# A change to a kernel

A Trainium2 kernel in raw Bass. Each change is traced through the code before it is run; then its result is given, and at the end why.

## The inputs

From the reference program:

~~~python
kernel_name = 'mk_adaln_d1_jaxref_r4_47b42b'
~~~

The reference program's inputs, by name, type and shape:

~~~text
L0_attn_input_: float32 [4, 512, 512]
L0_attn_in_proj_w: float32 [3136, 512]
L0_attn_conv1d_weight: float32 [2048, 1, 4]
L0_attn_conv1d_bias: float32 [2048]
L0_attn_z_bias: float32 [1024]
L0_attn_D: float32 [64]
L0_attn_out_proj_w: float32 [512, 1024]
L0_ffn_weight: float32 [512, 512]
L0_ffn_bias: float32 [512]
L0_c: float32 [4, 512]
L0_wmod: float32 [512, 3072]
~~~

## The kernel

This version passes the check below. Parts that the changes do not touch are left out, as marked.

~~~python
from contextlib import ExitStack
import concourse.bass as bass
from concourse import mybir
F32 = mybir.dt.float32
F32R = mybir.dt.float32r
ALU = mybir.AluOpType
ACT = mybir.ActivationFunctionType
P = 128
NB, L, D = 4, 512, 512
DI, NG, NS, NH = 1024, 8, 64, 64
HD = DI // NH
HG = NH // NG
KC = D // P
Q = 64
NC = L // Q
GP = NG // 2
U_TOK = 2 * Q
UPS = L // U_TOK
STEPS = GP * NB
# ... lines 20 to 26 stand in the diff
         (-0.905764919, 0.557237858),
         (-0.367799115, 0.925383539),
# ... lines 29 to 35 stand in the diff
    def n(self, per_step, off):
        return self.gp * (4 * per_step) + (per_step * self.b + off)
# ... lines 38 to 44 left out
def wait(eng, sem, count):
    if not isinstance(count, int) or count > 0:
        eng.wait_ge(sem, count)
class Shared:
    pass
def overlaid(nc, ctx, name, shape):
    with nc.sbuf_tensor(name, shape, F32R) as early:
# ... lines 52 to 54 left out
def adaln_kernel(nc, x, w_in, conv_w, conv_b, z_bias, d_skip, w_out, w_ffn, b_ffn, cond, w_mod, out):
    with ExitStack() as ctx:
        s = Shared()
        def sb(name, shape, dt=F32):
            return ctx.enter_context(nc.sbuf_tensor(name, shape, dt))
        s.bank = [ctx.enter_context(nc.psum_tensor(f"bank{i}", [P, 512], F32)) for i in range(6)]
        s.pair = ctx.enter_context(nc.psum_tensor("pair", [P, 2, 512], F32))
        s.bank += [s.pair[:, 0, :], s.pair[:, 1, :]]
        s.A, s.DB, s.XT, s.GB = (s.bank[4], s.bank[5], s.bank[0]), s.bank[1], s.bank[2], s.bank[3]
        s.ident = sb("ident", [P, P])
        s.mod_t = sb("mod_t", [P, 4, KC, NB])
        s.h_hi = sb("h_hi", [P, NB, KC, L], F32R)
        s.h_lo, h_place = overlaid(nc, ctx, "h_lo", [P, NB, KC, L])
# ... lines 68 to 73 left out
        s.ones = sb("ones", [P, P])
# ... lines 75 to 90 stand in the diff
        start = first_part(nc, s, ctx, x, w_in, conv_w, conv_b, z_bias, d_skip, cond, w_mod)
        main = main_part(nc, s, ctx, start, x, w_in, w_out, w_ffn, b_ffn)
        tail = tail_part(nc, s, ctx, main, x, out)
        with nc.Block() as block:
            @block.sync
            def _(sp):
# ... lines 97 to 99 left out
            def _(pe):
# ... lines 101 to 103 left out
            def _(act):
# ... lines 105 to 114 left out
def early_tail(nc, s, ctx):
    def sb(name, shape, dt=F32):
        return ctx.enter_context(nc.sbuf_tensor("t_" + name, shape, dt))
    def sem(name):
        return ctx.enter_context(nc.semaphore("t_" + name))
    with nc.sbuf_tensor("chain", [P, 2, 5, L], F32) as s.chain:
# ... lines 121 to 138 left out
def first_part(nc, s, outer, x, w_in, conv_w, conv_b, z_bias, d_skip, cond, w_mod):
    def sem(name):
# ... lines 141 to 147 stand in the diff
    grow = kept("grow", [2 * NB * KC, P])
    gs, ga = kept("gs", [P, 2, NB, KC]), kept("ga", [P, 2, NB, KC])
    with ExitStack() as ctx:
        def sb(name, shape, dt=F32):
            return ctx.enter_context(nc.sbuf_tensor("p_" + name, shape, dt))
# ... lines 153 to 168 stand in the diff
    zero_sc = sem("zero_sc")
    gate_abs, gate_v, gate_pe, gate_ready = sem("gate_abs"), sem("gate_v"), sem("gate_pe"), sem("gate_ready")
    ln_bn, ln_st, ln_eps, ln_rs, ln_n = sem("ln_bn"), sem("ln_st"), sem("ln_eps"), sem("ln_rs"), sem("ln_n")
    t_pe, h_act = sem("t_pe"), sem("h_act")
    h_lo = [sem("h_lo_pool"), sem("h_lo_dve")]
    wa_pe, wa_act, wa_dve, gpc_half = sem("wa_pe"), sem("wa_act"), sem("wa_dve"), sem("gpc_half")
    wt_pe, w_act, w_pool = sem("wt_pe"), sem("w_act"), sem("w_pool")
# ... lines 176 to 188 stand in the diff
    LOW_ON_DVE = (5, 7)
# ... lines 190 to 220 left out
    def sync(sp):
# ... lines 222 to 271 left out
        load_weights(4)
# ... lines 273 to 291 stand in the diff
        sp.wait_ge(d_dd[pb], 16)
# ... lines 293 to 299 stand in the diff
        pool.wait_ge(konst, 2)
# ... lines 301 to 334 stand in the diff
            b, k = n // KC, n % KC
            pool.wait_ge(h_act, n + 1)
            pool.tensor_tensor(s.h_lo[:, b, k, :], hf_of(n), s.h_hi[:, b, k, :].bitcast(F32),
                               ALU.subtract).then_inc(h_lo[0], 1)
# ... lines 339 to 345 left out
        def weights(n):
            t, w = W_TILE[n // 2], slice(2 * (n % 2), 2 * (n % 2) + 2)
# ... lines 348 to 357 stand in the diff
            low_part(n)
# ... lines 359 to 365 left out
        roots(4)
# ... lines 367 to 374 stand in the diff
        dve.wait_ge(x_ready(i), 16 * (i // 8 + 1))
# ... lines 376 to 378 left out
    def vector(dve, convolve, silu):
        for i, (first, _) in enumerate(LOG1P):
            ins = dve.memset(root[:, i:i + 1], first)
# ... lines 382 to 391 stand in the diff
                                 op0=ALU.add, op1=ALU.mult).then_inc(cond_step, 1)
        dve.wait_ge(cond_step, 3)
        dve.wait_ge(zero_sc, 1)
        dve.tensor_scalar(scT[:, :, 0:NB], MOD[:, 0:KC * NB].rearrange("p (k b) -> p k b", k=KC),
                          0.5, None, ALU.mult).then_inc(cond_step, 1)
# ... lines 397 to 400 left out
        def normalize(i):
            dve.wait_ge(ln_rs, rooted(i))
            if i >= 4:
                dve.wait_ge(t_pe, i - 3)
            dve.tensor_scalar(xn_of(i), x_of(i), mv[:, i, 0:1], rstd[:, i, 1:2],
                              ALU.subtract, ALU.mult).then_inc(ln_n, 1)
        def low_part(n):
            b, k = n // KC, n % KC
            dve.wait_ge(h_act, n + 1)
            dve.tensor_tensor(s.h_lo[:, b, k, :], hf_of(n), s.h_hi[:, b, k, :].bitcast(F32),
                              ALU.subtract).then_inc(h_lo[1], 1)
# ... lines 412 to 439 left out
        dve.tensor_scalar(s.gpc[:, :, :], s.gpc[:, :, :], 0.5, None, ALU.mult).then_inc(gpc_half, 1)
        statistics(dve, 14)
        statistics(dve, 15)
# ... lines 443 to 452 stand in the diff
        convolve(2)
# ... lines 454 to 473 left out
    def factors(dve, pb, these):
        e, pl = s.chain[:, pb, 1, :], s.chain[:, pb, 3, :]
# ... lines 476 to 481 left out
    def finish_times(dve, pb):
        dt, e, pl = (s.chain[:, pb, i, :] for i in (0, 1, 3))
        chained(dve, pb, 5)
        dve.tensor_tensor(dt, pl, dt, ALU.add).then_inc(a_v[pb], 1)
        chained(dve, pb, 6)
        dve.tensor_scalar(e, dt, DT_MAX, -1.0, ALU.min, ALU.mult).then_inc(a_v[pb], 1)
# ... lines 488 to 513 stand in the diff
    def end_copy(act, pb):
        act.wait_ge(we_pe, pb + 1)
        for i in range(UPS):
# ... lines 517 to 525 left out
    def squares(act, pb, these):
# ... lines 527 to 533 left out
    def scalar(act, linear, tanh):
        act.wait_ge(d_c, 16)
        act.activation(th4[:, :], c4[:, :], ACT.Tanh, scale=0.5).then_inc(cond_step, 1)
        def make_h(n):
# ... lines 538 to 540 left out
            scale, bias = s.mod_t[:, 0, k, b:b + 1], s.mod_t[:, 1, k, b:b + 1]
# ... lines 542 to 545 left out
        def weights(n):
# ... lines 547 to 550 left out
            if n >= 2:
                act.wait_ge(w_pool, n - 1)
            act.activation(wst[:, hh, :], w_bank(n), ACT.Copy).then_inc(w_act, 1)
        def copy_rows(late):
# ... lines 555 to 564 stand in the diff
        for n in range(4):
# ... lines 566 to 601 left out
    def gate_rows(act):
        softplus_inputs(act, 1)
        act.wait_ge(gate_pe, 1)
        act.activation(grow[:, :], MOD[0:2 * NB * KC, 0:P], ACT.Copy).then_inc(gate_ready, 1)
        squares(act, 1, range(0, 2))
    def end_turn(pe, pb):
        pe.wait_ge(a_act[pb], B_WE)
# ... lines 609 to 614 stand in the diff
        for k in range(KC if late else 2):
            ins = pe.transpose(dst[:, k * P:(k + 1) * P], row[:, late, k * P:(k + 1) * P], s.ident[:, :])
        ins.then_inc(mod_pe, 1)
    def dt_inputs(pe, pb, q):
# ... lines 619 to 621 left out
        first = 64 - 64 * q
# ... lines 623 to 636 left out
    def tensor(pe, project):
# ... lines 638 to 658 left out
        def turn(i):
# ... lines 660 to 663 left out
            if i == 8:
                pe.wait_ge(h_act, 8)
# ... lines 666 to 671 stand in the diff
                    pe.wait_ge(h_act, n - 5)
                ins = pe.transpose(hb(n)[:, (i % 4) * P:(i % 4 + 1) * P], xn_of(i)[:, k * P:(k + 1) * P], s.ident[:, :])
# ... lines 674 to 729 left out
        late_sections(1)
# ... lines 731 to 736 stand in the diff
        dt_inputs(pe, 1, 0)
        project(3, 0)
        project(3, 1)
# ... lines 740 to 747 stand in the diff
    start.weights_ready = lambda t: 2 * W_TILE.index(t) + 2
    return start
def tile_order():
# ... lines 751 to 755 left out
    order, at, end = list(pre), {}, {}
# ... lines 757 to 763 left out
        end[len(order)] = slot
# ... lines 765 to 776 left out
NWP, NWO, NWF = 12 * (GP - 1), 16, 8
OUT_UNIT = 50
def piece_at(slot):
    gp, r = slot // 64, slot % 64
# ... lines 781 to 791 left out
def main_part(nc, s, outer, start, x, w_in, w_out, w_ffn, b_ffn):
    with ExitStack() as ctx:
        def sb(name, shape, dt=F32):
            return ctx.enter_context(nc.sbuf_tensor("m_" + name, shape, dt))
        def sem(name):
            return outer.enter_context(nc.semaphore("m_" + name))
        m_ = Shared()
# ... lines 799 to 803 left out
        ea, y1 = sb("ea", [P, 2, 2, L]), sb("y1", [P, 2, 2, L])
        M = sb("M", [P, 2, 2, HG * Q])
# ... lines 806 to 808 left out
        S, S1 = sb("S", [P, 4, HG * HD]), sb("S1", [P, 2, HG * HD])
        t1 = sb("t1", [P, 2, L])
        s.Xp = Xp
        A, DB, XT, GB, YS = s.A, s.DB, s.XT, s.GB, s.pair
        cd_ready = [sem(f"cd_ready{i}") for i in range(2)]
        rl_ready, ea_ready, wraw_ready = ([sem(f"{n}{i}") for i in range(2)] for n in ("rl_ready", "ea_ready", "wraw_ready"))
# ... lines 815 to 822 stand in the diff
        w_pe, w_copied, w_lo_done = sem("w_pe"), sem("w_copied"), sem("w_lo_done")
        ones_ready = sem("ones_ready")
        LAST = STEPS - 1
# ... lines 826 to 833 stand in the diff
            first = (u % UPS) * U_TOK + c * Q
            return slice(first, first + Q)
# ... lines 836 to 847 left out
        def low_of(i):
# ... lines 849 to 851 left out
            return s.h_lo[:, (i - NWP) // 8, half, rows_of(i)]
# ... lines 853 to 860 stand in the diff
            cd_v = s.cd_d.rearrange("i (g q h) n -> i q g h n", g=GP, q=2)
            w_x = w_in[0:DI, :].rearrange("(g q p) d -> g q p d", q=2, p=P)
            w_bc = w_in[DI:2 * DI, :].rearrange("(o g p) d -> o g p d", o=2, p=P)
            w_z = w_in[2 * DI:3 * DI, :].rearrange("(g q p) d -> g q p d", q=2, p=P)
# ... lines 865 to 877 stand in the diff
                    sp.dma_start(ea[:, n % 2, q, :], for_heads).then_inc(ea_ready[n % 2], 16)
            def load_skips(n):
                wait(sp, t1_done, 2 * n)
# ... lines 881 to 883 left out
            def load_weights(gp, i):
                t = W_ORDER[i]
                src = w_x[gp, t] if t < 2 else w_bc[t - 2, gp] if t < 4 else w_z[gp, t - 4]
# ... lines 887 to 891 left out
            def load_last_weights(j):
# ... lines 893 to 895 left out
                if hh < 2:
                    src = w_out[r * P:(r + 1) * P, hh * D:(hh + 1) * D]
                else:
                    src = w_ffn[r * P:(r + 1) * P, :]
                    sp.wait_ge(w_pe, NWP + 4 if r < 2 else NWP)
                sp.dma_start(raw_of(j), src).then_inc(s.raw_ready[j], 16)
            def store(n):
                sp.wait_ge(y_out, 2 * n + 2)
                sp.dma_start(y_v[n // NB][:, :, n % NB * L:(n % NB + 1) * L], t1[:, :, :]).then_inc(y_stored, 16)
            def load_chunk_decays(pb):
                for q in range(2):
# ... lines 907 to 916 stand in the diff
            start.store_gates(sp)
            for v in range(-2, NU):
                n, i = v // UPS, v % UPS
                if v >= 0 and i == 0:
                    if n > 0:
                        store(n - 1)
# ... lines 923 to 935 stand in the diff
                    start.store_skips(sp, 1)
                if v == 4 or (v > 2 and i == 2 and n < LAST):
                    load_skips(v // UPS + (v != 4))
# ... lines 939 to 954 left out
                if v == 61:
                    sp.wait_ge(in_done, len(TILES))
                    load_tail_y(nc, s, sp, 0, 2)
# ... lines 958 to 964 stand in the diff
                load_gate(s, sp, 1, b)
        def store_last(sp):
            y_v = s.y_d.rearrange("(g q p) t -> g p q t", q=2, p=P)
            sp.wait_ge(y_out, 2 * STEPS)
            sp.dma_start(y_v[GP - 1][:, :, (NB - 1) * L:NB * L], t1[:, :, :]).then_inc(y_stored, 16)
        def tensor(pe, tail):
            def project(k, part):
                n, t = TILES[k]
                if part == 0:
# ... lines 974 to 981 left out
                    wait(pe, silu_done, k - 2)
                for m in range(6 * part, 6 * part + 6):
                    kc, w, h = m // 3, (s.w_hi, s.w_hi, s.w_lo)[m % 3], (s.h_hi, s.h_lo, s.h_hi)[m % 3]
# ... lines 985 to 995 stand in the diff
                    pe.wait_ge(silu_done, TILE_NO[n, 1] + 1)
                wait(pe, xp_done, u)
# ... lines 998 to 1072 left out
            for v in range(-2, NU):
                u = v + 2
                for sl in range(4):
# ... lines 1076 to 1081 left out
                    if sl == 0:
# ... lines 1083 to 1085 left out
                        if 0 <= v + 1 < NU:
# ... lines 1087 to 1096 stand in the diff
                    if sl == 1 and u < NU:
                        if slot >= 1 and piece_at(slot - 1) is not None:
                            pe.wait_ge(w_copied, piece_at(slot - 1) + 1)
# ... lines 1100 to 1102 left out
                    if v >= 0 and piece_at(slot) is not None:
                        if sl == 3:
                            pe.wait_ge(xp_done, u + 1)
                        weights(piece_at(slot))
# ... lines 1107 to 1112 stand in the diff
                        alpha()
        def scalar(act, tail):
            def linear(k):
# ... lines 1116 to 1119 left out
                scale, bias = (s.gpc[:, gp, o + KS - 1:o + KS], s.gpc[:, gp, o + KS:o + KS + 1]) if t < 4 else (0.5, s.gpc[:, gp, 16 + t:17 + t])
                act.activation(cv[:, k % 3, :], A[k % 3][:, :], ACT.Identity, scale=scale, bias=bias).then_inc(lin_done, 1)
            def tanh(k):
                if TILES[k][1] < 4:
                    act.wait_ge(conv_done, CONVS[k + 1])
# ... lines 1125 to 1134 stand in the diff
                wait(act, xw_done, u - 1)
                out = Xp[:, u % 2, :, :].rearrange("p (j e) (m d) -> p j (e m) d", e=2, d=HD)[:, :, 0:4:3, :]
                act.activation(out, XT[:, 0:2 * P].rearrange("p (j e d) -> p j e d", e=2, d=HD), ACT.Copy).then_inc(xp_done, 1)
# ... lines 1138 to 1160 left out
            for v in range(-2, NU):
                u = v + 2
                for sl in range(4):
# ... lines 1164 to 1172 left out
                    if (v, sl) == (0, 3):
                        start.squares(act, 1, range(4, 5))
                    if (v, sl) == (2, 1):
# ... lines 1176 to 1188 stand in the diff
                    if sl == 3 and v in SIGN_AT:
# ... lines 1190 to 1195 left out
        def vector(dve, tail):
# ... lines 1197 to 1208 left out
            def silu(k):
# ... lines 1210 to 1216 left out
                if t == 3 and n >= 2:
                    dve.wait_ge(yo_done, UPS * (n - 1))
                if t >= 4:
                    wait(dve, y_out, 2 * n)
                    dve.wait_ge(start.a_pe, 2)
# ... lines 1222 to 1233 stand in the diff
                dve.wait_ge(yo_done, u + 1)
                dve.wait_ge(g_done, min(u + 2, NU))
                first = 1 if i == 0 else 0
                dst, scale = (v[:, n % 2, :, tok(u)].rearrange("p q (c s) -> p c q s", c=2) for v in (y1, ea))
# ... lines 1238 to 1265 left out
            for v in range(-2, NU):
                for sl in range(4):
# ... lines 1268 to 1272 left out
                    if (v, sl) == (-1, 1):
                        start.skips(dve, 0)
                    if sl == 1 and 0 <= v + 1 < NU:
                        update(v + 1, 0)
# ... lines 1277 to 1282 stand in the diff
                    for k in due(slot, SILU_LAG):
# ... lines 1284 to 1288 left out
                    if (v, sl) == (0, 2):
                        start.factors(dve, 1, range(2, 3))
                    if (v, sl) == (0, 3):
                        start.factors(dve, 1, range(3, 5))
# ... lines 1293 to 1300 stand in the diff
                        signs(SIGN_AT[v - 1])
                    if (v, sl) == (NU - 1, 0):
                        tail.residual(dve, Step(0, 0))
        def close(dve):
# ... lines 1305 to 1309 left out
            dve.tensor_tensor(t1[:, :, :], t1[:, :, :], gate[:, :, :], ALU.mult).then_inc(y_out, 2)
        def gpsimd(pool, tail):
            def weigh(u):
# ... lines 1313 to 1320 stand in the diff
                pool.tensor_tensor(Xw[:, :, :].rearrange("p q (j e d) -> p (q j) e d", e=2, d=HD), src, w, ALU.mult).then_inc(xw_done, 1)
            def fade(u, c):
                n, b, gp = u // UPS, u // UPS % NB, u // (UPS * NB)
# ... lines 1324 to 1343 left out
            def gate_out(n, q):
# ... lines 1345 to 1347 left out
                pool.tensor_tensor(t1[:, q, :], t1[:, q, :], gate[:, q, :], ALU.mult).then_inc(y_out, 1)
            def split(i):
                if i >= NWP + NWO:
                    return
# ... lines 1352 to 1359 stand in the diff
                if v >= 4 and m == 0:
                    sum_up(done, 1)
                if 0 <= v + 1 < NU:
# ... lines 1363 to 1373 left out
                    gate_out(done, 1)
# ... lines 1375 to 1380 stand in the diff
                    if v == 61:
                        pool.wait_ge(w_pe, NWP + NWO + 4)
                    tail.low_y(pool, Step(0, v - 60))
        m_.store_last, m_.close = store_last, close
        m_.sync, m_.tensor, m_.scalar, m_.vector, m_.gpsimd = sync, tensor, scalar, vector, gpsimd
# ... lines 1386 to 1394 left out
def tail_part(nc, s, ctx, main, x, out):
    def sb(name, shape, dt=F32):
        return ctx.enter_context(nc.sbuf_tensor("t_" + name, shape, dt))
    def sem(name):
        return ctx.enter_context(nc.semaphore("t_" + name))
    KI, TT = DI // P, L // P
    hf, h_hi = sb("hf", [P, 2, KC, P]), sb("h_hi", [P, 2, KC, P], F32R)
    h_lo = sb("h_lo", [P, 2, KC, P], F32R)
    f1, o, small = sb("f1", [P, 2, D]), sb("o", [P, 2, D]), sb("small", [P, D])
    xn, _ = sb("xn", [P, 2, D]), sb("rest", [P, D])
# ... lines 1405 to 1411 left out
    konst, gb_read, scaled = sem("konst"), sem("gb_read"), sem("scaled")
    yhi_done, ylo_done, op_done = sem("yhi_done"), sem("ylo_done"), sem("op_done")
    gated, x2_done, bn_done, st_done, eps_done, pw_done, rs_done, xn_done = (
        sem(n) for n in ("gated", "x2_done", "bn_done", "st_done", "eps_done", "pw_done", "rs_done", "xn_done"))
    tr_done, hf_done, hhi_done, hlo_done, ffn_done, f1_done, res_done, o_done = (
        sem(n) for n in ("tr_done", "hf_done", "hhi_done", "hlo_done", "ffn_done", "f1_done", "res_done", "o_done"))
# ... lines 1418 to 1461 left out
        def normalize(st):
            wait(act, tr_done, st.n(1, -1))
            if is_first(st):
                act.wait_ge(main.silu_done, len(TILES))
            act.wait_ge(pw_done, st.n(1, 1))
            act.activation(rstd[:, st.b % 2, 2:3], down[:, st.b % 2:st.b % 2 + 1], ACT.Copy,
                           scale=rstd[:, st.b % 2, 1:2]).then_inc(rs_done, 1)
            act.wait_ge(rs_done, st.n(1, 1))
            act.activation(xn[:, st.b % 2, :], x2[:, st.b, :], ACT.Identity, scale=rstd[:, st.b % 2, 1:2],
                           bias=rstd[:, st.b % 2, 2:3]).then_inc(xn_done, 1)
# ... lines 1472 to 1506 left out
    def gpsimd(pool):
        def shift(b):
            pool.wait_ge(s.d_gb[b], 16)
            if b == 0:
                pool.wait_ge(main.w_copied, NWP + NWO + NWF)
            pool.tensor_tensor(gbias[:, b, :], s.gb[:, b, :], s.bias, ALU.mult).then_inc(gb_read, 1)
        def root(st):
            pool.wait_ge(eps_done, 2 * st.n(1, 1))
            pool.tensor_tensor(rstd[:, st.b % 2, 1:2], rstd[:, st.b % 2, 0:1], half[:, :], ALU.pow).then_inc(pw_done, 1)
        def step(st):
            if not is_last(st):
                root(st.next())
            if four_more(st):
                low_y(pool, ahead(st, 4))
            pool.wait_ge(gb_read, min(st.gp + 1, NB))
            pool.wait_ge(x2_done, st.n(1, 1))
            wait(pool, o_done, st.n(1, -1))
            if is_first(st):
                pool.wait_ge(main.yo_done, NU)
            pool.tensor_tensor(f1[:, st.b % 2, :], x2[:, st.b, :], gbias[:, st.gp, :], ALU.add).then_inc(res_done, 1)
            if st.b == 2 and st.gp < NB - 1:
                shift(st.gp + 1)
        pool.wait_ge(main.silu_done, len(TILES))
        pool.memset(half[:, :], -0.5).then_inc(konst, 1)
        pool.wait_ge(konst, 1)
        low_y(pool, ahead(FIRST, 2))
        root(FIRST)
        pool.wait_ge(s.d_bias, 16)
        shift(0)
        low_y(pool, ahead(FIRST, 3))
        run(step)
        total(pool, ahead(LAST, -1))
# ... lines 1539 to 1613 left out
        st, i = Step(n // TT, n % TT), n % 2
# ... lines 1615 to 1625 left out
    def tensor(pe):
        def turn(st):
            i = st.b % 2
            pe.wait_ge(xn_done, st.n(1, 1))
# ... lines 1630 to 1637 stand in the diff
        def linear(st):
# ... lines 1639 to 1688 left out
~~~

## The check

Each version is built for the chip and then run in the instruction-level simulator with its race detector on. The run must end, and the outputs must be finite and agree with the reference within bounds. A version can fail by a data race, a semaphore race, a deadlock, NaN or inf, wrong values, a read of memory that it has not written, or a refusal by the build. The simulator fills memory that was never written with NaN and refuses most reads of bytes that still belong to an earlier tile.

## Change 1, to the kernel above

~~~diff
--- before.py
+++ after.py
@@ -20,7 +20,6 @@
 NU = STEPS * UPS
 NT = 6
 KS = 4
-BIG = 16384.0
 DT_MAX = 87.0
 LOG1P_SCALE = 0.555573130
 LOG1P = [(-1.229345721, 0.078472854),
@@ -29,7 +28,6 @@
          (0.201126769, 0.726498473),
          (0.597938332, 0.203757772)]
 EPS = 1e-5
-R_NEG, R_POS, R_ALL = 64, 80, 84
 class Step:
     def __init__(self, gp, b):
         self.gp, self.b = gp, b
@@ -75,16 +73,17 @@
         s.y_d = nc.dram_tensor("y_scratch", (NG * P, NB * L), F32).ap()
         s.ea_d = nc.dram_tensor("ea_scratch", (NB * NH, L), F32).ap()
         s.dd_d = nc.dram_tensor("dd_scratch", (NB * NH, L), F32).ap()
-        s.a_d = nc.dram_tensor("a_scratch", (2, NB * NH, L), F32).ap()
+        s.a_d = nc.dram_tensor("a_scratch", (NB * GP, NC, 2 * HG * Q), F32).ap()
         s.cd_d = nc.dram_tensor("cd_scratch", (2, NH, 2 * NC), F32).ap()
         s.g_d = nc.dram_tensor("gate_scratch", (2, NB, D), F32).ap()
         s.w_hi, late = overlaid(nc, ctx, "w_hi", [P, NT, KC, P])
         s.ga, s.bias, s.alpha = late[:, 0:4, :, :].rearrange("p b k n -> p b (k n)"), *(
             late[:, 4 + i, :, :].rearrange("p k n -> p (k n)") for i in range(2))
-        with nc.sbuf_tensor("R", [R_ALL, 2, 2, HG * Q], F32R) as s.R:
+        with nc.sbuf_tensor("sums", [P, 2, 2, HG * Q], F32) as s.T:
             pass
         s.gb = sb("gb", [P, NB, D])
-        s.Lm = sb("Lm", [R_ALL, 2, 2, U_TOK], F32R)
+        s.less = sb("less", [P, GP, NB, UPS, 2 * HG])
+        s.tri = sb("tri", [P, Q])
         s.wend = sb("wend", [P, GP, NB, UPS, 2 * HG])
         s.gpc = sb("gpc", [P, GP, 4 * (KS + 1) + 2])
         early_tail(nc, s, ctx)
@@ -141,7 +140,7 @@
         return outer.enter_context(nc.semaphore("p_" + name))
     def kept(name, shape):
         return outer.enter_context(nc.sbuf_tensor("p_" + name, shape, F32))
-    chunk_on = kept("chunk_on", [P, L])
+    chunk_on = (s.chain[:, 1, 4, :], s.chain[:, 0, 2, :])
     scT, st, mv, rstd = kept("scT", [P, KC, 32]), kept("st", [P, 16, 6]), kept("mv", [P, 16, 2]), kept("rstd", [P, 16, 2])
     root = kept("root", [P, len(LOG1P)])
     half, dcol, cde = kept("half", [P, 1]), kept("dcol", [P, 1]), kept("cde", [P, 2, NC])
@@ -153,16 +152,16 @@
         c4, th4, row = sb("c4", [NB, D]), sb("th4", [NB, D]), sb("row", [P, 2, D])
         wa_raw, xn2, _ = sb("wa_raw", [NH, D]), sb("xn2", [P, 2, D]), sb("pad5", [P, 4, D])
         wraw, wst = sb("wraw", [P, 2, D]), sb("wst", [P, 2, 2 * P])
-        stage, hf = sb("stage", [R_ALL, 2 * HG * Q]), sb("hf", [P, 2, L])
+        _, hf = sb("pad6", [P, 2 * HG * Q]), sb("hf", [P, 2, L])
         wm = sb("wm", [P, KC, 2 * D])
         xt, xn = sb("xt", [P, 4, D]), sb("xn", [P, 2, D])
-        lstage, _ = sb("lstage", [R_ALL, 2 * U_TOK]), sb("pad2", [P, P])
+        _ = sb("pad2", [P, 3 * P])
         wa_hi, wa_lo, _ = sb("wa_hi", [P, KC, 3 * NH], F32R), sb("wa_lo", [P, KC, 3 * NH], F32R), sb("pad3", [P, 2, P])
         hf2 = sb("hf2", [P, 2, L])
     d_c, d_wa, d_small, d_gate = sem("d_c"), sem("d_wa"), sem("d_small"), sem("d_gate")
     d_scr, d_dd = [sem(f"d_scr{i}") for i in range(2)], [sem(f"d_dd{i}") for i in range(2)]
     d_x, d_wm, d_w = [sem(f"d_x{i}") for i in range(4)], [sem(f"d_wm{i}") for i in range(2)], [sem(f"d_w{i}") for i in range(2)]
-    konst, kcopy, zeroed = sem("konst"), sem("kcopy"), sem("zeroed")
+    konst, zeroed = sem("konst"), sem("zeroed")
     cond_step = sem("cond_step")
     mod_pe, mod_ready = sem("mod_pe"), sem("mod_ready")
     sec_pe, sec_cp = sem("sec_pe"), sem("sec_cp")
@@ -176,13 +175,14 @@
     a_pe, we_pe, we_ev = sem("a_pe"), sem("we_pe"), sem("we_ev")
     a_exp, a_act, a_v = ([sem(f"{n}{i}") for i in range(2)] for n in ("a_exp", "a_act", "a_v"))
     N_SMALL = 10 + 2
-    A_DT, A_SUM, A_END, A_LO = 7, 8, 9, 10
-    B_HI, B_EA, B_CD, B_WE = 1, 2, 3, 4
+    A_DT, A_SUM, A_END = 7, 8, 9
+    B_EA, B_CD, B_WE = 1, 2, 3
+    le_pe, le_ev = sem("le_pe"), sem("le_ev")
     a_skip, a_sq, a_root = sem("a_skip"), sem("a_sq"), sem("a_root")
     SA, CA, GA, SB, CB, GB = range(6)
     start = Shared()
-    start.d_scr, start.d_dd, start.h_lo, start.w_pool, start.zeroed, start.kcopy, start.we_ev = (
-        d_scr, d_dd, h_lo, w_pool, zeroed, kcopy, we_ev)
+    start.d_scr, start.d_dd, start.h_lo, start.w_pool, start.zeroed, start.we_ev, start.le_ev, start.konst = (
+        d_scr, d_dd, h_lo, w_pool, zeroed, we_ev, le_ev, konst)
     start.w_act, start.h_act, start.wt_pe, start.sec_pe, start.a_pe, start.d_gate, start.gpc_half = w_act, h_act, wt_pe, sec_pe, a_pe, d_gate, gpc_half
     W_TILE = (0, 1, 2, 3, 5, 4)
     W_BANK = (6, 2, 0, 5, 7, 0)
@@ -273,19 +273,22 @@
         load_weights(5)
         load_late_rows(2)
         load_late_rows(3)
+    def store_sums(sp, pb):
+        sp.wait_ge(a_v[pb], A_SUM)
+        for n in range(2 * GP):
+            rows = slice(2 * HG * n, 2 * HG * n + 2 * HG)
+            sp.dma_start(s.a_d[2 * GP * pb + n].rearrange("c (m s) -> m c s", s=Q),
+                         s.chain[rows, pb, 3, :].rearrange("m (c s) -> m c s", s=Q)).then_inc(d_scr[pb], 16)
+        sp.wait_ge(d_scr[pb], 2 * GP * 16)
     def store_decays(sp, pb):
         rows2 = slice(pb * P, pb * P + P)
-        hi, sums, ea = (s.chain[:, pb, i, :] for i in (2, 3, 4))
-        sp.wait_ge(a_act[pb], B_HI)
-        sp.dma_start(s.a_d[0, rows2, :], hi).then_inc(d_scr[pb], 16)
-        sp.wait_ge(a_v[pb], A_LO)
-        sp.dma_start(s.a_d[1, rows2, :], sums).then_inc(d_scr[pb], 16)
+        ea = s.chain[:, pb, 4, :]
         sp.wait_ge(a_act[pb], B_CD)
         sp.dma_start(s.ea_d[rows2, :], ea).then_inc(d_scr[pb], 16)
         for q in range(2):
             with nc.allow_non_contiguous_dma(reason="a few decays per head"):
                 sp.dma_start(s.cd_d[pb, :, q * NC:(q + 1) * NC], cde[64 * q:64 * q + 64, pb, :]).then_inc(d_scr[pb], 16)
-        sp.wait_ge(d_scr[pb], 5 * 16)
+        sp.wait_ge(d_scr[pb], (2 * GP + 3) * 16)
     def store_skips(sp, pb):
         sp.wait_ge(a_skip, 2 * pb + 2)
         sp.dma_start(s.dd_d[pb * P:pb * P + P, :], s.chain[:, pb, 0, :]).then_inc(d_dd[pb], 16)
@@ -293,7 +296,7 @@
     def store_gates(sp):
         sp.wait_ge(gate_ready, 1)
         sp.dma_start(s.g_d.rearrange("g b (k p) -> (g b k) p", p=P), grow[:, :]).then_inc(d_gate, 16)
-    def gpsimd(pool):
+    def gpsimd(pool, less_sums):
         pool.memset(half[:, :], -0.5).then_inc(konst, 1)
         pool.wait_ge(konst, 1)
         pool.memset(s.ident[:, :], 0.0).then_inc(konst, 1)
@@ -301,34 +304,20 @@
         pool.affine_select(out=s.ident[:, :], in_=s.ident[:, :], compare_op=ALU.not_equal, fill=1.0,
                            base=0, pattern=[[-1, P]], channel_multiplier=1).then_inc(konst, 1)
         pool.memset(scT[:, :, :], 0.0).then_inc(zero_sc, 1)
-        def constant_shapes():
-            mrow = stage[0:64, :].rearrange("p (h s) -> p h s", s=Q)
-            pool.wait_ge(gpc_half, 1)
-            pool.wait_ge(konst, 3)
-            pool.affine_select(out=mrow, in_=mrow, compare_op=ALU.is_ge, fill=-BIG,
-                               base=0, pattern=[[0, 2 * HG], [1, Q]], channel_multiplier=-1).then_inc(konst, 1)
-            lrow = lstage[0:64, :].rearrange("p (r z) -> p r z", z=Q)
+        def triangle():
+            pool.memset(s.tri[:, :], 1.0).then_inc(konst, 1)
             pool.wait_ge(konst, 4)
-            pool.affine_select(out=lrow, in_=lrow, compare_op=ALU.not_equal, fill=1.0,
-                               base=0, pattern=[[0, 4], [-1, Q]], channel_multiplier=1).then_inc(konst, 1)
-            drow = stage[64:80, :].rearrange("p (q h s) -> p q h s", q=2, h=HG)
-            pool.wait_ge(konst, 5)
-            pool.affine_select(out=drow, in_=drow, compare_op=ALU.not_equal, fill=-1.0,
-                               base=0, pattern=[[0, 2], [-1, HG], [0, Q]], channel_multiplier=1).then_inc(konst, 1)
-            pool.wait_ge(konst, 6)
-            pool.affine_select(out=drow, in_=drow, compare_op=ALU.not_equal, fill=-1.0,
-                               base=-HG, pattern=[[0, 2], [-1, HG], [0, Q]], channel_multiplier=1).then_inc(konst, 1)
-            ones = lstage[64:R_ALL, :].rearrange("p (q c z) -> p q c z", q=2, c=2)
-            even, odd = ones[:, :, 0, :], ones[:, :, 1, :]
-            pool.wait_ge(konst, 7)
-            pool.affine_select(out=even, in_=even, compare_op=ALU.is_ge, fill=0.0,
-                               base=17, pattern=[[0, 2], [0, Q]], channel_multiplier=-1).then_inc(konst, 1)
-            pool.wait_ge(konst, 8)
-            pool.affine_select(out=odd, in_=odd, compare_op=ALU.is_ge, fill=0.0,
-                               base=-18, pattern=[[0, 2], [0, Q]], channel_multiplier=1).then_inc(konst, 1)
-        def chunk_starts():
-            cmv = chunk_on[:, :].rearrange("p (c q) -> p c q", q=Q)
-            pool.wait_ge(konst, 9)
+            for c in range(2):
+                half_of = s.tri[Q * c:Q * c + Q, :]
+                pool.affine_select(out=half_of, in_=half_of, compare_op=ALU.is_ge, fill=0.0,
+                                   base=0, pattern=[[1, Q]], channel_multiplier=-1).then_inc(konst, 1)
+        def chunk_starts(pb):
+            cmv = chunk_on[pb].rearrange("p (c q) -> p c q", q=Q)
+            if pb == 0:
+                pool.wait_ge(gpc_half, 1)
+            else:
+                pool.memset(chunk_on[pb], 1.0).then_inc(konst, 1)
+                pool.wait_ge(konst, 8)
             pool.affine_select(out=cmv, in_=cmv, compare_op=ALU.not_equal, fill=0.0,
                                base=0, pattern=[[0, NC], [1, Q]], channel_multiplier=0).then_inc(konst, 1)
         def low_part(n):
@@ -348,10 +337,10 @@
             pool.wait_ge(w_act, n + 1)
             pool.tensor_tensor(s.w_lo[:, t, w, :], wst[:, n % 2, :].rearrange("p (k r) -> p k r", k=2),
                                s.w_hi[:, t, w, :].bitcast(F32), ALU.subtract).then_inc(w_pool, 1)
-        constant_shapes()
-        pool.wait_ge(konst, 9)
+        triangle()
+        pool.wait_ge(konst, 6)
         roots(0)
-        chunk_starts()
+        chunk_starts(0)
         roots(1)
         roots(2)
         for n in range(4):
@@ -367,8 +356,13 @@
         for n in range(8, 12):
             weights(n)
         pool.wait_ge(a_v[0], A_DT)
-        for n in range(8, 16):
+        for n in range(8, 12):
             low_part(n)
+        less_sums(pool, 0)
+        less_sums(pool, 1)
+        for n in range(12, 16):
+            low_part(n)
+        chunk_starts(1)
         pool.wait_ge(t_pe, 16)
         pool.memset(s.Xp[:, :, :, :], 0.0).then_inc(zeroed, 1)
     def statistics(dve, i):
@@ -382,10 +376,7 @@
         ins.then_inc(a_root, 1)
         dve.memset(wa_hi[:, :, :].bitcast(F32), 0.0)
         dve.memset(wa_lo[:, :, :].bitcast(F32), 0.0)
-        dve.memset(stage[:, :], 0.0)
-        dve.memset(lstage[0:64, :], 0.0)
-        dve.memset(lstage[64:R_ALL, :], 1.0)
-        dve.memset(chunk_on[:, :], 1.0).then_inc(gpc_half, 1)
+        dve.memset(chunk_on[0], 1.0).then_inc(gpc_half, 1)
         dve.wait_ge(d_c, 16)
         dve.wait_ge(cond_step, 1)
         dve.scalar_tensor_tensor(out=c4[:, :], in0=th4[:, :], scalar=1.0, in1=c4[:, :],
@@ -443,10 +434,9 @@
         factors(dve, 0, range(5))
         finish_times(dve, 0)
         sums(dve, 0)
-        normalize(12)
-        low_sums(dve, 0)
-        for i in range(13, 16):
+        for i in range(12, 16):
             normalize(i)
+        less_copy_first(dve)
         convolve(0)
         convolve(1)
         silu(0)
@@ -488,26 +478,34 @@
     def sums(dve, pb):
         end, pl = s.chain[:, pb, 1, :], s.chain[:, pb, 3, :]
         plv = pl.rearrange("p (c q) -> p c q", q=Q)
-        dve.wait_ge(konst, 10)
+        dve.wait_ge(konst, 7 if pb == 0 else 9)
         chained(dve, pb, A_DT)
-        dve.tensor_tensor_scan(out=pl, data0=chunk_on[:, :], data1=end, initial=0.0,
+        dve.tensor_tensor_scan(out=pl, data0=chunk_on[pb], data1=end, initial=0.0,
                                op0=ALU.mult, op1=ALU.add).then_inc(a_v[pb], 1)
         chained(dve, pb, A_SUM)
         dve.tensor_tensor(end.rearrange("p (c q) -> p c q", q=Q), plv[:, :, Q - 1:Q].broadcast_to([P, NC, Q]), plv,
                           ALU.subtract).then_inc(a_v[pb], 1)
-    def low_sums(dve, pb):
-        hi, pl = s.chain[:, pb, 2, :], s.chain[:, pb, 3, :]
-        dve.wait_ge(a_act[pb], B_CD)
-        dve.tensor_tensor(pl, pl, hi, ALU.subtract).then_inc(a_v[pb], 1)
+    def less_of(pb, i):
+        return (s.less[:, :, 2 * pb:2 * pb + 2, i, :],
+                s.DB[:, i * P:(i + 1) * P].rearrange("p (q g h) -> p g q h", q=2, g=GP))
+    def less_copy_first(dve):
+        dve.wait_ge(le_pe, 1)
+        for i in range(UPS):
+            dst, src = less_of(0, i)
+            dve.tensor_scalar(dst, src, -1.0, None, ALU.mult).then_inc(le_ev, 1)
+    def less_copy_second(act):
+        act.wait_ge(le_pe, 2)
+        for i in range(UPS):
+            dst, src = less_of(1, i)
+            act.activation(dst, src, ACT.Copy, scale=-1.0).then_inc(le_ev, 1)
     def skips(dve, pb):
         dt = s.chain[:, pb, 0, :]
         dve.reciprocal(dt, dt).then_inc(a_skip, 1)
         dve.wait_ge(a_skip, 2 * pb + 1)
         dve.tensor_scalar(dt, dt, dcol[:, 0:1], None, ALU.mult).then_inc(a_skip, 1)
     def decays(act, pb):
-        end, hi, pl, ea = (s.chain[:, pb, i, :] for i in (1, 2, 3, 4))
+        end, pl, ea = (s.chain[:, pb, i, :] for i in (1, 3, 4))
         act.wait_ge(a_v[pb], A_END)
-        act.activation(hi.bitcast(F32R), pl, ACT.Copy).then_inc(a_act[pb], 1)
         act.activation(ea, pl, ACT.Exp).then_inc(a_act[pb], 1)
         act.activation(cde[:, pb, :], pl.rearrange("p (c q) -> p c q", q=Q)[:, :, Q - 1], ACT.Exp).then_inc(a_act[pb], 1)
         act.activation(end, end, ACT.Exp).then_inc(a_act[pb], 1)
@@ -555,10 +553,6 @@
             act.wait_ge(sec_pe, 5 if late else 1)
             cols = slice(0, D if late else 2 * P)
             act.activation(row[:, late, cols], DTB[:, cols], ACT.Copy).then_inc(sec_cp, 1)
-        act.wait_ge(konst, 9)
-        for i in range(2):
-            act.activation(s.R[:, i, :, :].rearrange("p q n -> p (q n)"), stage[:, :], ACT.Copy).then_inc(kcopy, 1)
-            act.activation(s.Lm[:, i, :, :].rearrange("p q n -> p (q n)"), lstage[:, :], ACT.Copy).then_inc(kcopy, 1)
         act.wait_ge(wa_pe, 1)
         act.activation(wa_hi[:, :, 64:128], s.bank[5][:, 0:KC * NH].rearrange("p (k h) -> p k h", k=KC), ACT.Copy).then_inc(wa_act, 1)
         copy_rows(0)
@@ -609,6 +603,13 @@
         for i in range(UPS):
             ins = pe.transpose(s.XT[:, i * P:(i + 1) * P], s.chain[:, pb, 1, i * P:(i + 1) * P], s.ident[:, :])
         ins.then_inc(we_pe, 1)
+    def less_turn(pe, pb):
+        pe.wait_ge(a_v[pb], A_SUM)
+        if pb == 0:
+            pe.wait_ge(h_act, 9)
+        for i in range(UPS):
+            ins = pe.transpose(s.DB[:, i * P:(i + 1) * P], s.chain[:, pb, 3, i * P:(i + 1) * P], s.ident[:, :])
+        ins.then_inc(le_pe, 1)
     def turn_rows(pe, late):
         pe.wait_ge(sec_cp, 1 + late)
         dst = MOD if late else MODA
@@ -666,6 +667,7 @@
                 pe.wait_ge(w_act, 4)
             if i == 12:
                 pe.wait_ge(h_act, 12)
+                pe.wait_ge(le_ev, UPS)
             for k in range(KC):
                 n = 4 * b + k
                 if i == 4 and k >= 2:
@@ -731,6 +733,7 @@
         project(2, 0)
         project(2, 1)
         late_sections(2)
+        less_turn(pe, 0)
         late_sections(3)
         for i in range(12, 16):
             turn(i)
@@ -740,8 +743,9 @@
         pe.wait_ge(h_act, 14)
         end_turn(pe, 0)
     start.sync, start.tensor, start.scalar, start.vector, start.gpsimd = sync, tensor, scalar, vector, gpsimd
-    start.store_decays, start.store_skips, start.store_gates = store_decays, store_skips, store_gates
-    start.factors, start.finish_times, start.sums, start.low_sums, start.skips, start.squares = factors, finish_times, sums, low_sums, skips, squares
+    start.store_decays, start.store_skips, start.store_gates, start.store_sums = store_decays, store_skips, store_gates, store_sums
+    start.less_turn, start.less_copy = less_turn, less_copy_second
+    start.factors, start.finish_times, start.sums, start.skips, start.squares = factors, finish_times, sums, skips, squares
     start.decays, start.end_copy, start.end_turn = decays, end_copy, end_turn
     start.gate_turn, start.gate_rows, start.gate_values, start.wait_low = gate_turn, gate_rows, gate_values, wait_low
     start.turn_sections, start.dt_inputs, start.gate_sizes, start.mlp_columns = turn_sections, dt_inputs, gate_sizes, mlp_columns
@@ -815,8 +819,9 @@
         dd_ready = sem("dd_ready")
         in_done, lin_done, tap_done, conv_done, tanh_done, silu_done = (
             sem(n) for n in ("in_done", "lin_done", "tap_done", "conv_done", "tanh_done", "silu_done"))
-        d_done, exp_done, xt_done, xp_done, xw_done, bt_done, bt_read, g_done, m_done = (
-            sem(n) for n in ("d_done", "exp_done", "xt_done", "xp_done", "xw_done", "bt_done", "bt_read", "g_done", "m_done"))
+        taken, mask_done = sem("taken"), sem("mask_done")
+        exp_done, xt_done, xp_done, xw_done, bt_done, bt_read, g_done, m_done = (
+            sem(n) for n in ("exp_done", "xt_done", "xp_done", "xw_done", "bt_done", "bt_read", "g_done", "m_done"))
         yd_done, st_done, yo_done, s_part, s_new, yo_scaled, y1_done = (
             sem(n) for n in ("yd_done", "st_done", "yo_done", "s_part", "s_new", "yo_scaled", "y1_done"))
         t1_done, t2_done, y_out, y_stored = (sem(n) for n in ("t1_done", "t2_done", "y_out", "y_stored"))
@@ -826,8 +831,8 @@
         NP = NWP + NWO + NWF
         m_.in_done, m_.silu_done, m_.exp_done, m_.m_done, m_.yd_done, m_.xt_done, m_.t1_done = (
             in_done, silu_done, exp_done, m_done, yd_done, xt_done, t1_done)
-        m_.g_done, m_.yo_done, m_.y_out, m_.y_stored, m_.w_lo_done, m_.w_copied, m_.d_done = (
-            g_done, yo_done, y_out, y_stored, w_lo_done, w_copied, d_done)
+        m_.g_done, m_.yo_done, m_.y_out, m_.y_stored, m_.w_lo_done, m_.w_copied = (
+            g_done, yo_done, y_out, y_stored, w_lo_done, w_copied)
         def tok(u):
             return slice((u % UPS) * U_TOK, (u % UPS + 1) * U_TOK)
         def chunk(u, c):
@@ -853,8 +858,7 @@
         def n_new(u, c):
             return (u // UPS) * (NC - 1) + min(2 * (u % UPS) + c + 1, NC - 1)
         def sync(sp, tail):
-            a_v = s.a_d.rearrange("r (b g n) t -> r b g n t", b=NB, g=GP)
-            na_v = s.a_d.rearrange("r (b g q h) t -> r b g h q t", b=NB, g=GP, q=2)
+            a_v = s.a_d.rearrange("(b g) c n -> b g c n", g=GP)
             ea_v = s.ea_d.rearrange("(b g q h) t -> b g q h t", b=NB, g=GP, q=2)
             dd_v = s.dd_d.rearrange("(b g q h) t -> b g q h t", b=NB, g=GP, q=2)
             y_v = s.y_d.rearrange("(g q p) t -> g p q t", q=2, p=P)
@@ -865,13 +869,9 @@
             def load_decays(u):
                 gp, b = u // (NB * UPS), u // UPS % NB
                 for c in range(2):
-                    first = R_POS + 2 * c
-                    sp.dma_start(s.R[first:first + 2, u % 2, :, :].bitcast(F32).rearrange("r q (h s) -> r (q h) s", s=Q),
-                                 a_v[:, b, gp, :, chunk(u, c)]).then_inc(rl_ready[u % 2], 16)
-                for r in range(2):
-                    first = R_NEG + HG * r
-                    sp.dma_start(s.Lm[first:first + HG, u % 2, :, :].bitcast(F32),
-                                 na_v[r, b, gp, :, :, tok(u)]).then_inc(rl_ready[u % 2], 16)
+                    row = a_v[b, gp, 2 * (u % UPS) + c:2 * (u % UPS) + c + 1, :]
+                    sp.dma_start(s.T[Q * c:Q * c + Q, u % 2, :, :].rearrange("p q n -> p (q n)"),
+                                 row.broadcast_to([Q, 2 * HG * Q])).then_inc(rl_ready[u % 2], 16)
             def load_scales(n):
                 for q in range(2):
                     for_heads = ea_v[n % NB, n // NB, q].unsqueeze(1).broadcast_to([HG, HD, L])
@@ -907,10 +907,10 @@
                     sp.dma_start(cd[64 * q:64 * q + 64, pb, :, :, :],
                                  cd_v[pb, q].unsqueeze(0).broadcast_to([NS, GP, HG, 2 * NC])).then_inc(cd_ready[pb], 16)
             start.sync(sp)
-            sp.wait_ge(start.kcopy, 4)
-            start.store_decays(sp, 0)
+            start.store_sums(sp, 0)
             load_decays(0)
             load_decays(1)
+            start.store_decays(sp, 0)
             load_chunk_decays(0)
             sp.wait_ge(start.sec_pe, 5)
             load_scales(0)
@@ -923,13 +923,14 @@
                     if n < LAST:
                         load_scales(n + 1)
                 if v + 4 < NU:
-                    sp.wait_ge(d_done, 2 * (v + 2) + 2)
+                    sp.wait_ge(exp_done, 2 * (v + 2) + 2)
                     load_decays(v + 4)
                 if v == 0:
                     start.store_skips(sp, 0)
                     start.wait_low(sp, 4 * NB - 1)
                     load_skips(0)
                 if v == 3:
+                    start.store_sums(sp, 1)
                     start.store_decays(sp, 1)
                     load_chunk_decays(1)
                 if v == 5:
@@ -958,7 +959,7 @@
                     load_gate(s, sp, 0, 0)
                     load_tail_y(nc, s, sp, 0, 3)
                     sp.dma_start(s.bias, b_ffn.rearrange("(o n) -> o n", o=1).broadcast_to([P, D])).then_inc(s.d_bias, 16)
-            sp.wait_ge(d_done, 2 * NU)
+            sp.wait_ge(exp_done, 2 * NU)
             load_gate(s, sp, 1, 0)
             for b in range(1, NB):
                 load_gate(s, sp, 0, b)
@@ -985,11 +986,6 @@
                     ins = pe.matmul(A[k % 3][:, :], w[:, t, kc, :], h[:, n % NB, kc, :], start=(m == 0), stop=(m == 11))
                 if part == 1:
                     ins.then_inc(in_done, 1)
-            def decay(u, q):
-                if q == 0:
-                    pe.wait_ge(rl_ready[u % 2], 64 * (u // 2 + 1))
-                wait(pe, exp_done, 2 * u + q)
-                pe.matmul(DB[:, :], s.Lm[:, u % 2, q, :], s.R[:, u % 2, q, :], start=True, stop=True).then_inc(d_done, 1)
             def turn_x(u):
                 n = u // UPS
                 if u % UPS == 0:
@@ -1087,10 +1083,7 @@
                             states(v + 1)
                         if 0 <= v + 1 < NU:
                             gram(v + 1)
-                    if sl == 2 and u < NU:
-                        decay(u, 0)
                     if sl == 3 and u < NU:
-                        decay(u, 1)
                         turn_b(u)
                     if slot + 8 in PART_AT:
                         project(*PART_AT[slot + 8])
@@ -1107,6 +1100,7 @@
                     if (v, sl) == (4, 3):
                         pe.wait_ge(xp_done, u + 1)
                         start.end_turn(pe, 1)
+                        start.less_turn(pe, 1)
                     if slot in TAIL_AT:
                         tail.project(pe, *TAIL_AT[slot])
                     if (v, sl) == (NU - 1, 1):
@@ -1125,10 +1119,19 @@
                 else:
                     act.wait_ge(lin_done, k + 1)
                 act.activation(A[k % 3][:, :], cv[:, k % 3, :], ACT.Tanh).then_inc(tanh_done, 1)
-            def exponent(u, q):
-                act.wait_ge(d_done, 2 * u + q + 1)
+            def exponent_of_heads(u):
+                gp, b, i = u // (NB * UPS), u // UPS % NB, u % UPS
+                act.wait_ge(rl_ready[u % 2], 32 * (u // 2 + 1))
+                act.wait_ge(start.le_ev, UPS if b < 2 and gp == 0 else 2 * UPS)
                 wait(act, yd_done, u - 1)
-                act.activation(M[:, u % 2, q, :], DB[:, :], ACT.Exp).then_inc(exp_done, 1)
+                for h in range(HG):
+                    cols = slice(h * Q, h * Q + Q)
+                    ins = act.activation(M[:, u % 2, 0, cols], s.T[:, u % 2, 0, cols], ACT.Exp, bias=s.less[:, gp, b, i, h:h + 1])
+                ins.then_inc(exp_done, 1)
+            def exponent(u):
+                act.wait_ge(taken, u + 1)
+                wait(act, yd_done, u - 1)
+                act.activation(M[:, u % 2, 1, :], s.T[:, u % 2, 1, :], ACT.Exp).then_inc(exp_done, 1)
             def spread(u):
                 act.wait_ge(xt_done, u + 1)
                 wait(act, yd_done, u - 1)
@@ -1176,13 +1179,14 @@
                         start.decays(act, 1)
                     if (v, sl) == (5, 0):
                         start.end_copy(act, 1)
+                        start.less_copy(act)
                     for k in due(slot, {t: 1 for t in range(NT)}):
                         linear(k)
                     if sl == 2 and u < NU:
-                        exponent(u, 0)
                         spread(u)
+                        exponent_of_heads(u)
                     if sl == 3 and u < NU:
-                        exponent(u, 1)
+                        exponent(u)
                         copy_b(u)
                     for k in due(slot, TANH_LAG):
                         tanh(k)
@@ -1222,12 +1226,18 @@
                 dst = (xs[:, n % 2, 0, :], xs[:, n % 2, 1, :], Bt[:, n % 2, :], Ct[:, n % 2, :], gate[:, 0, :], gate[:, 1, :])[t]
                 dve.scalar_tensor_tensor(out=dst, in0=A[k % 3][:, :], scalar=1.0, in1=cv[:, k % 3, :],
                                          op0=ALU.add, op1=ALU.mult).then_inc(silu_done, 1)
+            def mask(u):
+                dve.wait_ge(g_done, u + 1)
+                if u == 0:
+                    dve.wait_ge(start.konst, 6)
+                g = YS[:, :, 384:384 + Q]
+                dve.tensor_tensor(g, g, s.tri[:, :].unsqueeze(1).broadcast_to([P, 2, Q]), ALU.mult).then_inc(mask_done, 1)
             def mix(u, q):
                 dve.wait_ge(exp_done, 2 * u + q + 1)
-                dve.wait_ge(g_done, u + 1)
+                dve.wait_ge(mask_done, u + 1)
                 m = M[:, u % 2, q, :].rearrange("p (h s) -> p h s", s=Q)
                 g = YS[:, q, 384:384 + Q].unsqueeze(1).broadcast_to([P, HG, Q])
-                dve.tensor_tensor(m, m, g, ALU.mult).then_inc(m_done, 1)
+                dve.scalar_tensor_tensor(out=m, in0=m, scalar=1.0, in1=g, op0=ALU.min, op1=ALU.mult).then_inc(m_done, 1)
             def collect(u):
                 n, i = u // UPS, u % UPS
                 dve.wait_ge(yd_done, u + 1)
@@ -1277,6 +1287,7 @@
                     if sl == 1 and v >= 0:
                         collect(v)
                     if sl == 2 and 0 <= v + 1 < NU:
+                        mask(v + 1)
                         update(v + 1, 1)
                         mix(v + 1, 0)
                         mix(v + 1, 1)
@@ -1293,8 +1304,6 @@
                         start.finish_times(dve, 1)
                     if (v, sl) == (1, 3):
                         start.sums(dve, 1)
-                    if (v, sl) == (2, 3):
-                        start.low_sums(dve, 1)
                     if (v, sl) == (4, 3):
                         start.skips(dve, 1)
                     if sl == 3 and v - 1 in SIGN_AT:
@@ -1313,8 +1322,6 @@
                 n, i = u // UPS, u % UPS
                 pool.wait_ge(xp_done, u + 1)
                 wait(pool, st_done, u)
-                if u == 0:
-                    pool.wait_ge(start.kcopy, 4)
                 pool.wait_ge(start.we_ev, UPS if u < 2 * UPS else 2 * UPS)
                 src = Xp[:, u % 2, :, :].rearrange("p (j e) (m d) -> p j (e m) d", e=2, d=HD)[:, :, 0:4:3, :]
                 w = s.wend[:, n // NB, n % NB, i, :].rearrange("p (j e) -> p j e", e=2).unsqueeze(3).broadcast_to([P, HG, 2, HD])
@@ -1352,8 +1359,15 @@
                 pool.wait_ge(w_copied, i + 1)
                 pool.tensor_tensor(low_of(i), wst[:, i % 2, :].rearrange("p (k r) -> p k r", k=2),
                                    high_of(i).bitcast(F32), ALU.subtract).then_inc(w_lo_done, 1)
+            def less_sums(pool, u):
+                gp, b, i = u // (NB * UPS), u // UPS % NB, u % UPS
+                pool.wait_ge(rl_ready[u % 2], 32 * (u // 2 + 1))
+                pool.wait_ge(start.le_ev, UPS if b < 2 and gp == 0 else 2 * UPS)
+                sums = s.T[:, u % 2, 1, :].rearrange("p (h s) -> p h s", s=Q)
+                pool.tensor_tensor(sums, sums, s.less[:, gp, b, i, HG:2 * HG].unsqueeze(2).broadcast_to([P, HG, Q]),
+                                   ALU.add).then_inc(taken, 1)
             pool.memset(s.ones[:, :], 1.0).then_inc(ones_ready, 1)
-            start.gpsimd(pool)
+            start.gpsimd(pool, less_sums)
             for v in range(-2, NU):
                 n, i = v // UPS, v % UPS
                 done, m = v // UPS - 1, v % UPS
@@ -1375,6 +1389,8 @@
                 if v > 0 and i == (2 if n == 0 else 1):
                     skip(n, 0)
                     skip(n, 1)
+                if 2 <= v + 3 < NU:
+                    less_sums(pool, v + 3)
                 if v >= 0 and i == UPS - 1 and n < LAST:
                     sum_up(n, 0)
                 if v in (60, 61):
@@ -1630,8 +1646,6 @@
             wait(pe, hf_done, st.n(1, -1))
             if st.n(1, 0) == 0:
                 pe.wait_ge(main.silu_done, len(TILES))
-            if st.n(1, 0) == 1:
-                pe.wait_ge(main.exp_done, 2 * NU)
             for k in range(KC):
                 ins = pe.transpose(TB[i][:, k * P:(k + 1) * P], xn[:, i, k * P:(k + 1) * P], s.ident[:, :])
             ins.then_inc(tr_done, 1)
~~~

### Trace

1. The hunks, in order.
- Constants `BIG`, `R_*` go.
- `s.a_d` becomes (16, 8, 1024). `R` becomes `s.T` "sums", still in the place that `s.gb` takes. `Lm` goes; `less` and `tri` come.
- `chunk_on` moves into `s.chain[:, 1, 4]` and `s.chain[:, 0, 2]`. `stage` and `lstage` become pads; `kcopy` goes.
- `A_LO`, `B_HI` go; `le_pe`, `le_ev` come.
- `store_sums` is split from `store_decays`; `d_scr` counts change.
- Pool: `triangle`, `chunk_starts(pb)`, two early `less_sums`.
- DVE: fewer memsets, `less_copy_first`, no `low_sums`. ACT: no `konst` 9 wait or copies, `less_copy_second`. PE: `less_turn`.
- Main: no `decay` matmuls; `load_decays` broadcasts; `exponent_of_heads`, `exponent`, `mask`, the new `mix`, `less_sums(v + 3)`.
- Tail: the `exp_done` wait before the second turn goes.

2. Space. `T` is 2·2·512·4 = 8192 bytes, as `R` was. `less` is 4·4·4·16·4 = 4096 and `tri` 256; `Lm` gave 2048 and `chunk_on` 2048. Growth is 256 bytes. `pad6` equals `stage` (4096), and the 1536-byte `pad2` equals `lstage` plus its old pad. The total cannot be formed.

3. Layout. A decay row is b·64 + g·16 + q·8 + h. `store_sums` takes rows 16n to 16n+15 into `a_d[8*pb + n]`, which is b·4+g, as [16, 8, 64] on both sides. `load_decays` reads `row` [1, 1024] spread over 64 partitions; the order (q h s) matches `T`. `less_of` splits column bl·64+g·16+qh into [P, 4, 2, 16] on both sides. With the scale of -1, exp(T + less) is exp(sum_s − sum_j). Correct.

4. `konst`. half 1, ident 2 and 3, tri 4, its halves 5 and 6, `chunk_starts(0)` 7, then memset 8 and select 9. The waits 4, 6, 7, 8, 9 agree, and Pool alone increments it. The two triangle halves write disjoint partitions and keep s ≥ j in each.

5. Does another writer hit the masks in `chain`? `chunk_on[0]` is `ea` of pb 1, written by `decays(act, 1)` only after `a_v[1]` reaches 9, past both scans. `chunk_on[1]` was `hi` of pb 0, whose writer is deleted; Pool fills it after seeing `le_ev` 4, which follows `sums(dve, 0)` on DVE. The bodies of `squares` are left out; pb 1's printed calls sit in `gate_rows` and main.

6. `T` slots. Each u adds 32 to `rl_ready[u % 2]`, and waits ask 32·(u//2+1): u=0 32, u=2 64, u=63 1024. `load_decays(v + 4)` waits `exp_done` 2(v+2)+2, so both exponentials of the previous tenant are done; the second waited for `taken`, so Pool's in-place add is done too. The gate loads into `gb` wait `exp_done` 2·NU.

7. Start-up deadlock? `less_sums(pool, 0)` needs `rl_ready` and `le_ev` 4. SP gets there after `a_v[0]` 8. DVE issues `normalize(12..15)`, needing at most `t_pe` 12, then `less_copy_first`. PE runs `less_turn(pe, 0)` ahead of turn 12, wanting `a_v[0]` 8 and `h_act` 9. Turn 12 then waits `le_ev` 4. Pool has done weights 0 to 11 and low parts 8 to 11 first. No cycle shows in the printed lines.

8. Steady state. Pool at v asks for load v+3, issued at SP v−1 after ACT's exponent(v+1), itself at ACT v−1. That needed `less_sums(v+1)` at Pool v−2. For u=8: `store_sums(sp, 1)` is at SP v=3, load 8 at v=4, `less_turn(pe, 1)` at (4,3), ACT's copy at (5,0), Pool's sum at v=5. `less_sums` covers 0, 1, then 2 to NU−1. At v=4n `gate_out` comes before `less_sums` in Pool's order, and the single `t1` buffer needs it before `skip`, so SP's `store` does not block.

9. `le_ev` has increments from DVE (four) and ACT (four). Could ACT meet the wait for 4? ACT follows `le_pe` 2, issued by PE past its own `le_ev` 4 wait at turn 12. Ordered. `a_act` now counts 1, 2, 3, matching `B_EA`, `B_CD`, `B_WE`. `d_scr` reaches 128 then 176.

10. `mask` reads and writes columns 384:448 of banks 6 and 7. The Trainium skill's PSUM page says a same-bank, same-quadrant access by two engines errors. `mask(v + 1)` waits `g_done` v+2, as `mix` did, and sits before `mix` on DVE; `collect(v)` already waited for that gram. The yd matmuls consume what `mix` signals by `m_done`. One PSUM input, fp32 output: legal. DVE's read-after-write goes through `mask_done`.

11. Does `mix` yield NaN? Above the diagonal exp may grow large; `min` with 1.0 bounds it before the multiplication by a masked 0. The time sums come from at most 64 values of dt, so an overflow on the way needs an unusually large sum. Valid entries are at most 1.

12. DB. With `decay` gone, bank 1 carries h turns and two `less_turn` uses. The first waits `h_act` 9; `hb` is left out. The second is read by ACT at (5,0). The tail's `TB` turns wait `xn_done`, an ACT signal issued later in that strict FIFO, which covers the removed `exp_done` wait.

13. Waits that left with blocks. `weigh` and SP lose `kcopy`, which counted ACT's copies from `stage` and `lstage` into `R` and `Lm`; those copies are gone now. ACT loses `konst` 9, which also followed DVE's memsets of `wa_hi` through `gpc_half`. Is ACT's write `wa_hi[:, :, 64:128]` still after the memset? Only `wa_pe` 1 remains. Should PE turn `c4` (fed by DVE after those memsets) before `wa_raw`, the order holds; should it turn `wa_raw` first, nothing orders them. PE's opening lines are left out, so this stays open.

14. Forecast. Counts, layout, slot reuse and mask order agree through the last trip. The riskiest new access is DVE's in-place `mask` in PSUM, closed by `dve.wait_ge(g_done, u + 1)`. The remaining doubt is step 13's lost order, possible but unshown, then space. A pass is expected; a data race is the likeliest failure.

Verdict before the run: it passes the check (chance of passing: 66 in 100).

### Result

The version passed the check. It also gave the right result on a Trainium2 chip.

## Why change 1 passed

A near version failed with a data race:

~~~text
RaceCondition: Serialization hazard (Pool instruction with Q7 core 0 reading SBUF partitions 64-79 then Pool instruction with Q7 core 4 reading SBUF partitions 64-79): the earlier instruction is Pool instruction #13 and engine Pool is only synchronized with Pool instructions through #11 when the current instruction issues; two Q7 cores both reading, or both writing, the same 16 SBUF partitions at the same time can corrupt data and hang the Pool engine (seen on trn2 hardware). Make the Pool engine wait for the earlier instruction's completion before it issues the current one.
Earlier instruction:
[cut]
~~~

From that version to this one:

~~~diff
--- before.py
+++ after.py
@@ -339,4 +339,5 @@
                                s.w_hi[:, t, w, :].bitcast(F32), ALU.subtract).then_inc(w_pool, 1)
         triangle()
+        pool.wait_ge(konst, 6)
         roots(0)
         chunk_starts(0)
~~~

The place where the near version broke is Pool's hand-over from `triangle()` to `roots(0)`. The loop in `triangle()` takes `s.tri[Q * c:Q * c + Q, :]`, so its second `affine_select` starts at partition 64. The Q7 cores are counted from that start, so core 0 serves partitions 64-79. An instruction that starts at partition 0 gives those same partitions to core 4.

The line that keeps it right is `pool.wait_ge(konst, 6)` between `triangle()` and `roots(0)`. Counting `konst`, 4 comes with the `s.tri` memset and 5 and 6 with the two selects. The sixth is the select on the upper half, so the wait covers its completion.

The near version differs only by lacking that line. Its message names core 0 and then core 4 reading partitions 64-79, with Pool synchronized through #11 and not #13. The earlier of the pair is the second select, the only Pool instruction printed up to there that starts at partition 64. The later is likely the first instruction of `roots(0)`, whose body is left out. The rule comes from the message. The GPSIMD page supports its base: consecutive Pool instructions are no barrier between the cores.

The same clash between the `s.tri` memset, which starts at partition 0, and the second select is closed by `pool.wait_ge(konst, 4)`.

The trace in hindsight. The forecast was right, but its reasons missed the place where the near version broke. Step 4 counted the wait for 6 correctly and noted disjoint halves. It checked the count only, not which Q7 core serves partitions 64-79 in the second select and in the instructions that follow it. Step 12 left `hb` unseen, and step 7 rested on the printed lines alone for the absence of a cycle. The result settles the doubts of steps 2, 7 and 13 for this version: it fits, it ends, and no race was reported on `wa_hi`. PE's opening lines, which would show why step 13 closes, are still left out.

To carry over. When a Pool instruction is put on a slice that starts at a partition other than 0, check that a wait that covers its completion, or an explicit drain, stands before the next Pool instruction that also reads, or also writes, the same partitions from another start.
